# A change to a kernel

A Trainium2 kernel in raw Bass. Each change is traced through the code before it is run; then its result is given, and at the end why.

## The kernel

This version passes the check below. Parts that the changes do not touch are left out, as marked.

~~~python
import struct
from contextlib import ExitStack
import concourse.bass as bass
from concourse import mybir
class Steps:
    def __init__(self, eng, sem):
        self.eng, self.sem, self.base, self.count = eng, sem, 0, 0
    def done(self, instruction):
        self.add(instruction)
        self.wait()
    def add(self, instruction):
        instruction.then_inc(self.sem, 1)
        self.count += 1
        return self.count
    def until(self, count):
        self.eng.wait_ge(self.sem, self.base + count)
    def wait(self):
        self.eng.wait_ge(self.sem, self.base + self.count)
# ... lines 19 to 28 left out
def wait(eng, sem, count):
    if not isinstance(count, int) or count > 0:
        eng.wait_ge(sem, count)
def lm_tower_kernel(nc, x, pos_table, nest_table, seg_table, tok_w, w_qkv, w_out, b_out, proj,
# ... lines 33 to 36 left out
    i32 = mybir.dt.int32
# ... lines 38 to 40 left out
    AX = mybir.AxisListType
    B, S = x.shape
    P = 128
    D = tok_w.shape[1]
    SEQS = B
    TILES = B * S // P
    HEADS, DH = 8, 64
    HC = HEADS // 2
    HD = HEADS * DH
    NNEST, NSEG = nest_table.shape[0], seg_table.shape[0]
    E = w_gate.shape[1]
    E_BITS = (E - 1).bit_length()
    FF = w_one.shape[2]
    FC = FF // P
    TOP = 2
    LN_EPS, D_EPS, TOP_EPS = 1e-5, 1e-4, 0.01
    SLOT = 32
    PARTS = 3
    D_EPS_PARTS = bf16_parts(D_EPS, PARTS)
# ... lines 60 to 66 stand in the diff
    ROW = D + 2 * E
    PLACES = CHOICES + E * P + EMPTIES * P
    IDLE = 20
    HALF = SEQS // 2
    L0, L1 = HALF, SEQS - 2
# ... lines 72 to 82 stand in the diff
    assert EARLY < SUMMED_BY <= FTILES - 2 * RING and SUMMED_BY % 2 == 0
    def live(n, count=SEQS):
        return not isinstance(n, int) or 0 <= n < count
    def sequences(eng, step, body, per=None):
        for p in range(-2, L0):
            body(p, p % 2, p // 2)
        start = step.base + step.count if step else 0
        with eng.Fori(0, (L1 - L0) // 2) as i:
            if step:
                step.base, step.count = start + i * per, 0
            for a in range(2):
                body(2 * i + L0 + a, a, i + L0 // 2)
            if step:
                assert step.count == per, step.count
        if step:
            step.base, step.count = start + per * ((L1 - L0) // 2), 0
        for p in range(L1, SEQS):
            body(p, p % 2, p // 2)
# ... lines 101 to 118 left out
        def until(self, last):
            for n in range(self.next, last):
                if n == EARLY - 2 and self.known is not None:
                    self.eng.wait_ge(self.known, 2)
                if n == EARLY - 2 or (n > 0 and n % RING == 0):
                    self.experts = load_experts(self.eng, self.groups, max(n, 0) // RING)
                self.body(n, n % RING, n // RING, self.experts(n - max(n, 0) // RING * RING))
            self.next = last
        def rest(self):
            self.until(EARLY)
    def slot_tiles(eng, body, step=None, per=None, groups=None, loops=SUMMED_BY // RING - EARLY // RING):
# ... lines 130 to 148 left out
    with ctx:
        def sb(name, shape, dt=f32):
            return ctx.enter_context(nc.sbuf_tensor(name, shape, dt))
        def pb(name, shape):
            return ctx.enter_context(nc.psum_tensor(name, shape, f32))
        def sem(name):
            return ctx.enter_context(nc.semaphore(name))
        ident = sb("ident", [P, P])
        before = sb("before", [P, P], bf16)
# ... lines 158 to 197 left out
        qkv_table = sb("qkv_table", [TR, 3, HD], bf16)
# ... lines 199 to 206 left out
        seg_count = sb("seg_count", [B, S], i32)
        seg_int = sb("seg_int", [B, S], i32)
        segments = sb("segments", [B, S], bf16)
        row_of = sb("row_of", [TR, 2 * (HALF * S + P)], bf16)
        one_hot = sb("one_hot", [TR, 2, P + S], bf16)
        change = sb("change", [TR, 2, S], bf16)
# ... lines 213 to 221 stand in the diff
        d_inv = sb("d_inv", [P, HEADS])
        heads_out = sb("heads_out", [P, 2, HD])
        oT = sb("oT", [P, 2, HC, P])
        h = sb("h", [P, TILES, D])
        stats2 = sb("stats2", [P, 2, 6])
# ... lines 227 to 231 left out
        top_id = sb("top_id", [P, 2, E], u32)
# ... lines 233 to 239 left out
        last_weight = sb("last_weight", [P, 2, TOP])
        last_chosen_w = sb("last_chosen_w", [P, 2, TOP, E])
# ... lines 242 to 244 left out
        weight = sb("weight", [P, 2, TOP])
        next_row = sb("next_row", [P, E])
        row_at = sb("row_at", [P, 2, E])
        row_id = sb("row_id", [P, 3, 2, TOP], i32)
        tiles_to = sb("tiles_to", [P, E])
# ... lines 250 to 257 stand in the diff
        counts = sb("counts", [P, 2 * E])
        taken_to = sb("taken_to", [P, E])
        taken = sb("taken", [P, E])
        shared = sb("shared", [P, E])
# ... lines 262 to 275 stand in the diff
        slot_rows = spent[:, 0:RING * ROW].rearrange("p (a r) -> p a r", a=RING)
        y = heads_out[:, :, :].rearrange("p a c -> p (a c)")[:, 0:RING * D].rearrange("p (a d) -> p a d", a=RING)
# ... lines 278 to 297 stand in the diff
        ps_oy = pb("ps_oy", [P, HD])
        ps_ln = pb("ps_ln", [P, HD])
        ps_ctx = ps_qT[:, 0:HC * (DH + 1)].rearrange("p (c d) -> p c d", c=HC)
        heads = ps_out[:, :, 0:HC * (DH + 1)].rearrange("p r (c d) -> p r c d", c=HC)
# ... lines 302 to 308 stand in the diff
        s_tok = sem("tokens_in")
# ... lines 310 to 319 left out
        s_vec = sem("vector_chain")
# ... lines 321 to 332 left out
        s_tab_out = sem("qkv_tables_split")
# ... lines 334 to 340 left out
        s_emb = sem("embedding_done")
# ... lines 342 to 350 stand in the diff
        s_oT, s_oTr = sem("oT_done"), sem("oT_ready")
        s_y, s_h2 = sem("y_done"), sem("h2_ready")
        s_mom2 = sem("moments2_ready")
# ... lines 354 to 375 left out
        s_down, s_yb = sem("down_done"), sem("y_biased_ready")
# ... lines 377 to 383 stand in the diff
        s_out = sem("out_written")
# ... lines 385 to 397 left out
        def read_sum(eng, n):
# ... lines 399 to 404 left out
            for k in range(TOP):
                eng.dma_start(y_sum[:, k, at, :], y_at[k][:, at, :]).then_inc(s_read[c], 16)
        def write_summed(eng, c):
            eng.wait_ge(s_sum, c + 1)
            write(eng, c * Y_TILES, c * Y_TILES + Y_TILES, h[:, c * Y_TILES:c * Y_TILES + Y_TILES, :])
        def read_last(eng, k):
            landed(eng, FTILES)
            eng.wait_ge(s_sum, Y_LAST)
# ... lines 413 to 422 left out
        def weighed(eng, p):
            if isinstance(p, int) and p in LAST:
                eng.wait_ge(s_last_weighed, p - LAST[0] + 1)
            else:
                wait(eng, s_weighed, p + 1)
# ... lines 428 to 431 left out
        def _(sp):
# ... lines 433 to 448 left out
            for j, first, last, done in ((0, 0, 2 * HEAD_SEQS, s_row_head), (0, 2 * HEAD_SEQS, B, s_row),
                                         (1, 0, B, s_row)):
                at = j * (HALF * S + P) + P + first * P
                for r in range(PARTS):
                    sp.dma_start(row_of[SLOT * r:SLOT * r + SLOT, at:at + (last - first) * P],
                                 ids_dram[:, j, first:last, :].rearrange("(k o) b s -> k o (b s)", o=1)
                                 .to_broadcast([2, SLOT // 2, (last - first) * P])).then_inc(done, 16)
# ... lines 456 to 469 left out
            for a in range(2):
                sp.wait_ge(s_slots[a], 16 * 2 * TOP * EARLY_SEQS // 2)
            for n in range(RING):
                sp.dma_start(slot_rows[:, n, :], slots_dram[bass.ds(firsts[n], P), :]).then_inc(s_slot[n], 16)
            def load_ahead(n, a, i, experts):
# ... lines 475 to 478 left out
                elif isinstance(n, int) and n >= 0:
                    sp.wait_ge(s_meta, min(n + 1, FTILES))
# ... lines 481 to 484 left out
            for e in range(E):
                early.until(EARLY - RING - E + e)
                pad(sp, e)
            early.until(EARLY - RING)
# ... lines 489 to 491 left out
            for a in range(2):
# ... lines 493 to 502 stand in the diff
        def _(pool):
# ... lines 504 to 530 left out
            for a in range(2):
                nc.gpsimd.memset(v_ones[:, a, :, DH:DH + 1], 1.0).then_inc(s_ones, 1)
# ... lines 533 to 555 left out
            def take_wait():
                step.wait()
                step.add(nc.gpsimd.tensor_tensor(spare[:, :], minus_half[:, :], ln_eps[:, :], ALU.add))
            def scale(p, a):
# ... lines 560 to 562 left out
                if first:
                    pool.wait_ge(s_mom, p + 3)
                    wait(pool, s_vo, 2 * p + 2)
                if second_norm:
                    pool.wait_ge(s_mom2, p)
                    wait(pool, s_xhat2, p - 2)
# ... lines 569 to 594 left out
            def scatter(p, a, first=0, last=2 * TOP):
                pool.wait_ge(s_id, p + 1)
                take_wait()
                for j, k in [(n // TOP, n % TOP) for n in range(first, last)]:
                    nc.gpsimd.indirect_dma_start(
                        slots_dram[:, :], bass.IndirectOffsetOnAxis(row_id[:, place_of(p, a), j, k:k + 1], 0),
                        rows[:, place_of(p, a), j, :], None)\
                        .then_inc(s_late[a] if isinstance(p, int) and p >= EARLY_SEQS else s_slots[a], 16)
            def sequence(p, a, half):
# ... lines 604 to 607 left out
                if isinstance(p, int) and p == 1:
                    make_padding()
                scale(p, a)
            sequences(pool, step, sequence, 24)
            def place_y(n, a, i, experts):
                if not live(n, FTILES):
                    return
                pool.wait_ge(s_yr, n + 1)
                pool.sem_inc(s_turn, 1)
# ... lines 617 to 631 stand in the diff
            weigh(q, q % 2)
            pool.wait_ge(s_weighed, q + 1)
            scatter(q, q % 2)
            scale(SEQS, 0)
            for n in range(2 * TOP):
# ... lines 637 to 639 left out
            for n in range(2 * TOP):
# ... lines 641 to 646 left out
        def _(act):
# ... lines 648 to 650 left out
            for r in range(2):
                act.dma_start(proj_diag[DH * r:DH * r + DH, DH * r:DH * r + DH], proj[:, :]).then_inc(s_att_w, 16)
            act.dma_start(out_rows[:, :], w_out[:, :]).then_inc(s_att_w, 16)
            act.dma_start(gate_w[:, :], w_gate[:, :]).then_inc(s_gate_w, 16)
            act.dma_start(gate_b[:, :], b_gate.rearrange("(o d) -> o d", o=1).to_broadcast([P, E])).then_inc(s_gate_w, 16)
            def table_mid(n):
                act.wait_ge(s_tab_one, n + 1)
                nc.scalar.activation(qkv_table[0:2 * SLOT, n, :], rest_one[:, n, :], ACT.Copy).then_inc(s_tab_mid, 1)
            def table_low(n):
                act.wait_ge(s_tab_two, n + 1)
                nc.scalar.activation(qkv_table[0:SLOT, n, :], rest_two[:, n, :], ACT.Copy).then_inc(s_tab_out, 1)
            act.wait_ge(s_t1, 1)
            nc.scalar.activation(rows_T[:, :], ps_q[:, 0:2 * P + 2 * TR], ACT.Copy).then_inc(s_t1c, 1)
            act.wait_ge(s_t1, 2)
            nc.scalar.activation(proj_T[:, :], ps_k[:, 0:P], ACT.Copy).then_inc(s_t1c, 1)
# ... lines 666 to 668 left out
            nc.scalar.activation(w_in[:, 0, :], ps_out[:, 0, :], ACT.Copy, scale=DH ** -0.5).then_inc(s_w_in, 1)
            act.wait_ge(s_wT, 2)
            nc.scalar.activation(w_in[:, 1, :], ps_out[:, 1, :], ACT.Copy).then_inc(s_w_in, 1)
            act.wait_ge(s_tab, 1)
            nc.scalar.activation(qkv_table[:, 0, :], ps_oy[0:TR, :], ACT.Copy).then_inc(s_tab_hi, 1)
            act.wait_ge(s_wT, 3)
            nc.scalar.activation(w_in[:, 2, :], ps_v[:, :], ACT.Copy).then_inc(s_w_in, 1)
            act.wait_ge(s_tab, 2)
            nc.scalar.activation(qkv_table[:, 1, :], ps_qT[0:TR, :], ACT.Copy).then_inc(s_tab_hi, 1)
# ... lines 678 to 682 left out
            nc.scalar.activation(qkv_table[:, 2, :], ps_out[0:TR, 0, :], ACT.Copy).then_inc(s_tab_hi, 1)
# ... lines 684 to 698 stand in the diff
                nc.scalar.activation(v_ones[:, a, :, 0:DH], ps_v[:, :].rearrange("p (h d) -> p h d", h=HEADS),
                                     ACT.Copy, scale=rstd[:, b, a:a + 1]).then_inc(s_vo, 1)
            def qT_copy(t, a):
                act.wait_ge(s_qT, t + 1)
                wait(act, s_o, t - 1)
                nc.scalar.activation(qT[:, a, :, :], ps_qT[:, :], ACT.Copy).then_inc(s_qTr, 1)
            def context_copy(t, a):
                act.wait_ge(s_c, t + 1)
                nc.scalar.activation(context[:, a, :, :], ps_ctx, ACT.Copy).then_inc(s_cr, 1)
# ... lines 708 to 713 left out
            def normalize_second(p, a):
                act.wait_ge(s_norm, p + 4)
                for k in range(2):
                    last = nc.scalar.activation(rows[:, place_of(p, a), k, 0:D],
                                                h[:, span(2 * p + k, 1), :].rearrange("p o d -> p (o d)"),
                                                ACT.Identity, bias=shift2[:, 1 - a, k:k + 1],
                                                scale=rstd[:, 1 - a, 2 + k:3 + k])
                last.then_inc(s_xhat2, 1)
            def exps_of(p):
                act.wait_ge(s_below, p + 1)
                weighed(act, p - 1)
                nc.scalar.activation(exps[:, :, :], below[:, :, :], ACT.Exp).then_inc(s_exps, 1)
            def sequence(p, a, half):
                for j in range(2):
                    t = 2 * p + j
                    np_, nb = (p, a) if j == 0 else (p + 1, 1 - a)
                    more = live(t + 1, TILES)
                    if j == 1 and live(p - 2):
                        wait(act, s_slots[a], 16 * 2 * TOP * (half - 1))
                        normalize_second(p - 2, a)
# ... lines 734 to 740 stand in the diff
                    if j == 0 and live(p - 3):
                        exps_of(p - 3)
                    if j == 1 and live(p - 2):
                        x2T_copy(p - 2, a)
# ... lines 745 to 751 stand in the diff
            exps_of(SEQS - 3)
# ... lines 753 to 755 left out
            def slot_tile(n, a, i, experts):
                if live(n + 1, FTILES):
                    act.wait_ge(s_sT, n + 2)
                    nc.scalar.activation(sT[:, (a + 1) % 2, :], ps_slot[:, 0:P], ACT.Copy).then_inc(s_sTr, 1)
                if live(n, FTILES):
                    act.wait_ge(s_up[0], n + 1)
                    wait(act, s_down, n - 1)
# ... lines 763 to 766 left out
                if live(n - 2, FTILES):
# ... lines 768 to 771 left out
                    nc.scalar.activation(y[:, b, :], y_biased[:, b % 2, :], ACT.Copy,
                                         scale=slot_w[:, b, :]).then_inc(s_yr, 1)
# ... lines 774 to 778 left out
            act.wait_ge(s_late[0], 16 * 2 * TOP)
# ... lines 780 to 795 left out
        def _(dve):
# ... lines 797 to 810 left out
            nc.vector.tensor_tensor(tok_c[:, :, :], tok_rows[:, :, :], tok_mean[:, :, None].to_broadcast([P, 3, D]),
                                    ALU.subtract).then_inc(s_tok_c, 1)
# ... lines 813 to 842 left out
            def hot(p, a):
                wait(dve, s_emb, p - 1)
# ... lines 845 to 847 left out
            def change_of(p, a):
                dve.wait_ge(s_hot, p + 1)
                wait(dve, s_v, 2 * p - 2)
# ... lines 851 to 856 left out
            def moments_of(a, st, first, out_sem):
                for j in range(2):
                    last = nc.vector.bn_aggr(moments[:, a, first + j, :], st[:, j, :])
                last.then_inc(out_sem, 1)
            def embed(p, a):
                dve.wait_ge(s_emb, p + 1)
# ... lines 863 to 878 stand in the diff
            def divide(t, a):
                nc.vector.tensor_tensor(
                    heads_out[:, a, :].rearrange("p (c r d) -> p r c d", r=2, c=HC), heads[:, :, :, 0:DH],
                    d_inv[:, :].rearrange("p (r c) -> p r c", r=2)[:, :, :, None].to_broadcast([P, 2, HC, DH]),
                    ALU.mult).then_inc(s_or, 1)
            def residual(t):
                dve.wait_ge(s_y, t + 1)
                at = h[:, span(t, 1), :].rearrange("p o d -> p (o d)")
                nc.vector.tensor_tensor(at, ps_oy[:, 0:D], at, ALU.add).then_inc(s_h2, 1)
            def read_logits(p):
                dve.wait_ge(s_lg, p + 1)
                nc.vector.tensor_tensor(logits[:, :, :], ps_ln[:, 0:2 * E].rearrange("p (j e) -> p j e", j=2),
                                        gate_b[:, None, :].to_broadcast([P, 2, E]), ALU.add).then_inc(s_lgr, 1)
# ... lines 892 to 899 left out
            def below_top(p):
                wait(dve, s_exps, p)
                nc.vector.tensor_tensor(below[:, :, :], top[:, :, :], top[:, :, 0:1].to_broadcast([P, 2, E]),
                                        ALU.subtract).then_inc(s_below, 1)
            def choose(p):
                weighed(dve, p - 1)
                return step.add(nc.vector.tensor_tensor(
                    chosen[:, :, :, :], expert_id[:, None, None, :].to_broadcast([P, 2, TOP, E]),
                    top_id[:, :, 0:TOP, None].to_broadcast([P, 2, TOP, E]), ALU.is_equal))
            def mark():
                nc.vector.tensor_tensor(mask[:, :, :], chosen[:, :, 0, :], chosen[:, :, 1, :], ALU.add)\
                    .then_inc(s_mask, 1)
            def read_ranks(p):
                dve.wait_ge(s_rank, p + 1)
                return step.add(nc.vector.tensor_tensor(row_at[:, :, :], ps_ln[:, 0:2 * E].rearrange("p (j e) -> p j e", j=2),
                                                 next_row[:, None, :].to_broadcast([P, 2, E]), ALU.add))
# ... lines 916 to 918 left out
            def rows_of_choices():
                return step.add(nc.vector.tensor_tensor(chosen_at[:, :, :, :], chosen[:, :, :, :],
                                                 row_at[:, :, None, :].to_broadcast([P, 2, TOP, E]), ALU.mult))
            def give_rows(p, a):
# ... lines 923 to 958 stand in the diff
                    hot(p + 2, a)
                if choice:
                    located = rows_of_choices()
                if live(t - 1, TILES):
                    residual(t - 1)
                if choice:
                    step.until(located)
# ... lines 966 to 997 stand in the diff
                wait(dve, s_norm, p + 1)
                step.wait()
                if live(p):
                    residual(t - 1)
                if live(p - 2):
                    found = find_top()
                if live(p + 2):
                    moments_of(a, stats, 0, s_mom)
                if live(p - 2):
                    step.until(found)
# ... lines 1008 to 1024 left out
            def ranks(p, a):
                read_ranks(p)
                step.wait()
                move_next_row()
                rows_of_choices()
                step.wait()
                give_rows(p, a)
            def gates(p):
# ... lines 1033 to 1035 left out
                step.wait()
                find_top_ids()
                below_top(p)
                step.wait()
                choose(p)
                step.wait()
# ... lines 1042 to 1057 left out
            def words_of(first, last):
                count = last - first
                step.done(nc.vector.tensor_tensor(digits[:, 0:count, :], by_group[:, first:last, :],
                                                  digit[:, None, :].to_broadcast([P, count, RING]), ALU.mult))
                step.done(nc.vector.tensor_reduce(group_f[:, 0:count], digits[:, 0:count, :], AX.X, ALU.add))
                step.done(nc.vector.scalar_tensor_tensor(group_f[:, 0:count], by_group[:, first + 1:last + 1, 0],
                                                         float(E ** RING), group_f[:, 0:count], ALU.mult, ALU.add))
                nc.vector.scalar_tensor_tensor(group_experts[:, first:last], by_group[:, first + 1:last + 1, 1],
                                               float(E ** (RING + 1)), group_f[:, 0:count], ALU.mult, ALU.add)\
                    .then_inc(s_groups, 1)
            def tiles_up_to(which):
# ... lines 1069 to 1071 left out
                step.wait()
# ... lines 1073 to 1113 left out
            def later_tiles():
                experts_of(later_to, 2 * E, LATER)
                nc.vector.tensor_tensor(tile_row[:, EARLY:FTILES], first_f[:, 0:LATER], later_row[:, :], ALU.add)\
                    .then_inc(s_tiles, 1)
            def later_words():
                step.done(nc.vector.tensor_scalar(second_list[:, :], expert_f[:, 0:LATER], float(E), -float(E),
                                                  ALU.is_ge, ALU.mult))
                step.done(nc.vector.tensor_tensor(expert_f[:, 0:LATER], expert_f[:, 0:LATER], second_list[:, :], ALU.add))
# ... lines 1122 to 1128 stand in the diff
                    last_rest_of_qkv(2)
                if isinstance(p, int) and p == L1:
                    early_counts()
                if isinstance(p, int) and p == L1 + 1:
# ... lines 1133 to 1136 left out
                if isinstance(p, int) and p == L1:
                    early_tiles()
            dve.wait_ge(s_row_gap, 2)
            dve.wait_ge(s_row_head, 16 * PARTS)
# ... lines 1141 to 1147 stand in the diff
            step.wait()
            mark()
# ... lines 1150 to 1152 left out
            def slot_tile(n, a, i, experts):
                if live(n, FTILES):
                    dve.wait_ge(s_up[1], n + 1)
                    wait(dve, s_down, n - 1)
# ... lines 1157 to 1166 left out
                if live(n + 1, FTILES):
                    wait(dve, s_yb, n - 1)
                    nc.vector.tensor_copy(w2_tile[:, (a + 1) % 3, :], w2_all[:, :, :].rearrange("p e d -> p (e d)")
                                          [:, bass.ds(experts[1] * ((FC + 1) * D), (FC + 1) * D)]).then_inc(s_w2, 1)
                if live(n + 2, FTILES):
                    nc.vector.tensor_copy(w1_tile[:, (a + 2) % 3, :], w1_all[:, bass.ds(experts[2] * FF, FF)])\
                        .then_inc(s_w1, 1)
                if live(n - 1, FTILES):
                    dve.wait_ge(s_down, n)
# ... lines 1176 to 1189 stand in the diff
            early.until(2)
            ranks(SEQS - 3, 1)
            early.until(3)
            dve.wait_ge(s_h2, TILES)
            stats_of(SEQS - 1, stats2)
            step.wait()
            moments_of(0, stats2, 2, s_mom2)
# ... lines 1197 to 1213 left out
            later_tiles()
            early.until(25)
# ... lines 1216 to 1221 stand in the diff
                step.done(nc.vector.tensor_tensor(y_last[:, 0, at, :], y_last[:, 0, at, :], y_last[:, 1, at, :], ALU.add))
                nc.vector.tensor_tensor(y_last[:, 0, at, :], y_last[:, 0, at, :],
                                        h[:, SUMMED + c * Y_TILES:SUMMED + c * Y_TILES + Y_TILES, :], ALU.add)\
                    .then_inc(s_tot, 1)
        @block.tensor
        def _(pe):
# ... lines 1228 to 1232 left out
            idn = ident[:, :]
# ... lines 1234 to 1236 left out
            nc.tensor.transpose(ps_q[:, 2 * P + TR:2 * P + 2 * TR], seg_rows[:, :], ident[0:TR, 0:TR]).then_inc(s_t1, 1)
            pe.wait_ge(s_att_w, 16 * ATT_DMAS)
            nc.tensor.transpose(ps_k[:, 0:P], proj_diag[:, :], idn).then_inc(s_t1, 1)
# ... lines 1240 to 1252 left out
            def table_product(n, ps):
                pe.wait_ge(s_w_in, n + 1)
                nc.tensor.matmul(ps, zT[:, 0:TR], w_in[:, n, :], start=True, stop=True).then_inc(s_tab, 1)
            def position_product(n, j, ps, stop):
                return nc.tensor.matmul(ps, zT[:, TR + j * P:TR + j * P + P], w_in[:, n, :], start=True, stop=stop,
                                        skip_group_check=not stop)
            pe.wait_ge(s_zTc, 1)
            table_product(0, ps_oy[0:TR, :])
            for c in range(HC):
# ... lines 1262 to 1269 stand in the diff
            for a in range(2):
                last = nc.tensor.matmul(ps_ln[:, D + a * D:2 * D + a * D], rows_T[:, a * P:a * P + P], tok_rows[:, 0, :],
                                        start=True, stop=True)
            last.then_inc(s_wT, 1)
            position_product(2, 0, ps_v[:, :], False)
            pe.wait_ge(s_tab_out, 2)
            for c in range(HC):
                last = nc.tensor.transpose(ps_qT[:, c * P:c * P + P], out_rows[:, c * P:c * P + P], idn)
# ... lines 1278 to 1281 left out
            def embed(p, a):
# ... lines 1283 to 1285 left out
                else:
                    wait(pe, s_h, p)
                for j in range(2):
# ... lines 1289 to 1331 stand in the diff
                wait(pe, s_or, t)
                for r in range(2):
                    nc.tensor.matmul(heads[:, r, :, DH], part_ones[:, :], eps_parts[:, :], start=True, stop=False,
                                     skip_group_check=True)
                pe.wait_ge(s_cr, t + 1)
                for c in range(HC):
                    for r in range(2):
                        at = slice(DH * r, DH * r + DH)
                        last = nc.tensor.matmul(heads[:, r, c, :], qT[at, a, c, :], context[at, a, c, :], start=False,
                                                stop=(c == HC - 1), skip_group_check=True)
                last.then_inc(s_o, 1)
            def o_transpose(t, a):
                pe.wait_ge(s_or, t + 1)
                wait(pe, s_h2, t)
# ... lines 1346 to 1379 left out
            def sequence(p, a, half):
                for j in range(2):
                    t = 2 * p + j
                    na, nj = (a, 1) if j == 0 else (1 - a, 0)
                    more = live(t + 1, TILES)
# ... lines 1385 to 1394 stand in the diff
                        o_transpose(t - 1, 1 - j)
# ... lines 1396 to 1401 left out
                    if more:
# ... lines 1403 to 1408 left out
            def slot_tile(n, a, i, experts):
                if live(n + 1, FTILES):
                    b = (a + 1) % RING
                    pe.wait_ge(s_slot[b], 16 * (i + 1 if b == a + 1 else i + 2))
                    wait(pe, s_sTr, n + 1)
                    nc.tensor.transpose(ps_slot[:, 0:P], slot_rows[:, b, 0:D], idn).then_inc(s_sT, 1)
                if live(n, FTILES):
                    pe.wait_ge(s_sTr, n + 1)
                    pe.wait_ge(s_w1, n + 1)
                    for half in range(2):
                        wait(pe, s_hid[half], n - 1)
# ... lines 1420 to 1424 left out
                if live(n - 1, FTILES):
# ... lines 1426 to 1429 left out
                    wait(pe, s_yb, n - 2)
# ... lines 1431 to 1435 left out
            nc.tensor.transpose(ps_b1, b1_rows[:, :], ident[0:E * FC, 0:E * FC]).then_inc(s_b1, 1)
# ... lines 1437 to 1444 left out
            pe.wait_ge(s_h2, TILES)
# ... lines 1446 to 1478 left out
~~~

## The check

Each version is built for the chip and then run in the instruction-level simulator with its race detector on. The run must end, and the outputs must be finite and agree with the reference within bounds. A version can fail by a data race, a semaphore race, a deadlock, NaN or inf, wrong values, a read of memory that it has not written, or a refusal by the build. The simulator fills memory that was never written with NaN and refuses most reads of bytes that still belong to an earlier tile.

## Change 1, to the kernel above

~~~diff
--- before.py
+++ after.py
@@ -60,7 +60,7 @@
     TR = SLOT * PARTS
     CHOICES = TOP * B * S
     CAP = B * S + P
-    FTILES = CHOICES // P + E
+    FTILES = (CHOICES + E * (P - 1)) // P
     EMPTY = E * CAP
     EMPTIES = FTILES - CHOICES // P
     SLOTS = EMPTY + EMPTIES * P
@@ -72,11 +72,13 @@
     LAST = (SEQS - 2, SEQS - 1)
     HEAD_SEQS = 2
     RING = 6
+    GROUPS = -(-FTILES // RING)
     DIGITS = RING + 2
     assert DIGITS * E_BITS <= 24
     EARLY_SEQS = L1 - 2
     EARLY = 6 * RING
     LATER = FTILES - EARLY
+    LISTED = max(EARLY, LATER)
     assert TOP * EARLY_SEQS * S // P - E + 1 >= EARLY
     SUMMED = 2 * EARLY_SEQS
     SUMMED_BY = TOP * EARLY_SEQS * S // P + E
@@ -213,9 +215,8 @@
         stats = sb("stats", [P, 2, 6])
         moments = sb("moments", [P, 2, 4, 2])
         rstd = sb("rstd", [P, 2, 4])
-        qk_max = sb("qk_max", [P, 2, HEADS])
-        q_prime = sb("q_prime", [P, 2, HD])
-        k_prime = sb("k_prime", [P, 2, HD])
+        qk_max = sb("qk_max", [P, 2 * HEADS])
+        qk_prime = sb("qk_prime", [P, 2, 2, HD])
         v_ones = sb("v_ones", [P, 2, HEADS, DH + 1])
         context = sb("context", [P, 2, HC, DH + 1])
         qT = sb("qT", [P, 2, HC, P])
@@ -250,8 +251,8 @@
         shift_at = sb("shift_at", [P, 2 * E + 1])
         shift_by = sb("shift_by", [P, 2 * E])
         no_tiles = sb("no_tiles", [P, 2 * E])
-        past = sb("past", [P, LATER, 2 * E])
-        past_by = sb("past_by", [P, LATER, 2 * E])
+        past = sb("past", [P, LISTED, 2 * E])
+        past_by = sb("past_by", [P, LISTED, 2 * E])
         rows_of = sb("rows_of", [P, 2, E])
         rows_of_up = sb("rows_of_up", [P, 2, E], i32)
         tiles_by = sb("tiles_by", [P, 2, E], i32)
@@ -262,14 +263,14 @@
         later_at = sb("later_at", [P, 2 * E + 1])
         later_to = sb("later_to", [P, 2 * E])
         later_row = sb("later_row", [P, LATER])
-        expert_f = sb("expert_f", [P, LATER])
+        expert_f = sb("expert_f", [P, LISTED])
         second_list = sb("second_list", [P, LATER])
-        first_f = sb("first_f", [P, LATER])
-        tile_expert = sb("tile_expert", [P, FTILES + RING])
+        first_f = sb("first_f", [P, LISTED])
+        tile_expert = sb("tile_expert", [P, GROUPS * RING + RING])
         digit = sb("digit", [P, RING])
-        digits = sb("digits", [P, FTILES // RING, RING])
-        group_f = sb("group_f", [P, FTILES // RING])
-        group_experts = sb("group_experts", [P, FTILES // RING], i32)
+        digits = sb("digits", [P, GROUPS, RING])
+        group_f = sb("group_f", [P, GROUPS])
+        group_experts = sb("group_experts", [P, GROUPS], i32)
         tile_row = sb("tile_row", [P, FTILES], i32)
         pad_at = sb("pad_at", [P, E], i32)
         spent = qkv_rows[:, :, :].rearrange("p a c -> p (a c)")
@@ -278,20 +279,21 @@
         sT = sb("sT", [P, 2, P])
         w1_tile = sb("w1_tile", [P, 3, FF])
         w2_tile = sb("w2_tile", [P, 3, (FC + 1) * D])
-        hT = k_prime[:, :, :].rearrange("p a (c t) -> p a c t", c=FC)
+        hT = qk_prime[:, 0, :, :].rearrange("p a (c t) -> p a c t", c=FC)
         y_biased = spent[:, RING * ROW:RING * ROW + 2 * D].rearrange("p (a d) -> p a d", a=2)
         slot_w = sb("slot_w", [P, RING, 1])
         place = sb("place", [P, RING, 1], i32)
         Y_TILES = 4
         Y_LAST = (TILES - SUMMED) // Y_TILES
         Y_SUMS = SUMMED // Y_TILES
+        SUM_FROM, SUM_EVERY = SUMMED_BY + 5, 3
         y_sum = sb("y_sum", [P, TOP, SUMMED, D])
         y_last = y_sum[:, :, 0:TILES - SUMMED, :]
         rest = y_sum[0:2 * SLOT, :, :, :].rearrange("p k t d -> p (k t d)")[:, 0:6 * HD]
         rest_one = rest[0:2 * SLOT, 0:3 * HD].rearrange("p (n c) -> p n c", n=3)
         rest_two = rest[0:SLOT, 3 * HD:6 * HD].rearrange("p (n c) -> p n c", n=3)
-        ps_q = pb("ps_q", [P, HD])
-        ps_k = pb("ps_k", [P, HD])
+        ps_qk = pb("ps_qk", [P, 2, HD])
+        ps_q, ps_k = ps_qk[:, 0, :], ps_qk[:, 1, :]
         ps_v = pb("ps_v", [P, HD])
         ps_qT = pb("ps_qT", [P, HD])
         ps_out = pb("ps_out", [P, 2, HD])
@@ -302,7 +304,7 @@
         ps_slot, ps_y = ps_qT, (ps_oy, ps_v)
         ps_b1 = ps_q[:, 0:E * FC]
         BLOCKS = (range(FC - 1), range(FC - 1, FC))
-        ps_up = ((ps_q[:, :], ps_k[:, :]), (ps_out[:, 0, :], ps_out[:, 1, :]))
+        ps_up = ((ps_q, ps_k), (ps_out[:, 0, :], ps_out[:, 1, :]))
         ids_dram = nc.dram_tensor("ids_dram", [2, 2, B, P], bf16)
         slots_dram = nc.dram_tensor("slots_dram", [SLOTS, ROW], f32)
         y_dram = nc.dram_tensor("y_dram", [PLACES, D], f32)
@@ -342,9 +344,9 @@
         s_h = sem("h_ready")
         s_mom, s_norm = sem("moments_ready"), sem("norm_scales_ready")
         s_change = sem("one_hot_change_ready")
-        s_q, s_k, s_v = sem("q_done"), sem("k_done"), sem("v_done")
-        s_qs, s_ks = sem("q_shifted"), sem("k_shifted")
-        s_qp, s_kp, s_vo = sem("q_prime_ready"), sem("k_prime_ready"), sem("v_ready")
+        s_qk, s_v = sem("q_and_k_done"), sem("v_done")
+        s_qks = sem("q_and_k_shifted")
+        s_qkp, s_vo = sem("q_and_k_prime_ready"), sem("v_ready")
         s_c, s_cr = sem("context_done"), sem("context_ready")
         s_qT, s_qTr = sem("qT_done"), sem("qT_ready")
         s_o, s_or = sem("out_done"), sem("heads_out_ready")
@@ -377,7 +379,7 @@
         s_meta, s_yr = sem("slot_weights_ready"), sem("y_ready")
         s_placed = [sem(f"y_in_dram{a}") for a in range(RING)]
         s_read = [sem(f"y_in{c}") for c in range(Y_SUMS)]
-        s_both, s_sum = sem("both_y_added"), sem("y_added_to_h")
+        s_first, s_sum = sem("first_y_added_to_h"), sem("both_y_added_to_h")
         s_back = [sem(f"last_y_in{c}") for c in range(Y_LAST)]
         s_tot = sem("last_totals_ready")
         s_turn = sem("turns_to_place")
@@ -493,10 +495,11 @@
                 sp.wait_ge(s_late[a], 16 * 2 * TOP * (SEQS - EARLY_SEQS) // 2)
             early.rest()
             slot_tiles(sp, load_ahead)
-            for c in range(Y_SUMS - 1):
+            for c in range(Y_LAST):
                 write_summed(sp, c)
             read_last(sp, 0)
-            write_summed(sp, Y_SUMS - 1)
+            for c in range(Y_LAST, Y_SUMS):
+                write_summed(sp, c)
             write_last(sp, 1)
             sp.wait_ge(s_out, 16 * (Y_SUMS + Y_LAST))
         @block.gpsimd
@@ -617,15 +620,6 @@
                 nc.gpsimd.indirect_dma_start(
                     y_dram[:, :], bass.IndirectOffsetOnAxis(place[:, a, :], 0),
                     y[:, a, :], None).then_inc(s_placed[a], 16)
-                if isinstance(n, int) and n % 2 == 0:
-                    add_both((n - SUMMED_BY) // 2 - 1)
-            def add_both(c):
-                if not live(c, Y_SUMS):
-                    return
-                pool.wait_ge(s_read[c], 16 * TOP)
-                at = slice(c * Y_TILES, c * Y_TILES + Y_TILES)
-                nc.gpsimd.tensor_tensor(y_sum[:, 0, at, :], y_sum[:, 0, at, :], y_sum[:, 1, at, :], ALU.add)\
-                    .then_inc(s_both, 1)
             early = EarlyTiles(pool, place_y)
             early.load()
             q = SEQS - 3
@@ -684,15 +678,11 @@
             table_mid(2)
             act.wait_ge(s_out_T, 1)
             nc.scalar.activation(out_w[:, :, :], ps_qT[:, :], ACT.Copy).then_inc(s_out_w, 1)
-            def q_exp(t, p, b, a):
+            def qk_exp(t, p, b, a):
                 act.wait_ge(s_norm, p + 1)
-                act.wait_ge(s_qs, t + 1)
-                nc.scalar.activation(q_prime[:, a, :], q_prime[:, a, :], ACT.Exp, scale=rstd[:, b, a:a + 1])\
-                    .then_inc(s_qp, 1)
-            def k_exp(t, b, a):
-                act.wait_ge(s_ks, t + 1)
-                nc.scalar.activation(k_prime[:, a, :], k_prime[:, a, :], ACT.Exp, scale=rstd[:, b, a:a + 1])\
-                    .then_inc(s_kp, 1)
+                act.wait_ge(s_qks, t + 1)
+                nc.scalar.activation(qk_prime[:, a, :, :], qk_prime[:, a, :, :], ACT.Exp, scale=rstd[:, b, a:a + 1])\
+                    .then_inc(s_qkp, 1)
             def v_copy(t, b, a):
                 act.wait_ge(s_v, t + 1)
                 wait(act, s_c, t - 1)
@@ -734,7 +724,7 @@
                     if live(p):
                         context_copy(t, j)
                     if more:
-                        q_exp(t + 1, np_, nb, 1 - j)
+                        qk_exp(t + 1, np_, nb, 1 - j)
                         if isinstance(t, int) and t == -1:
                             table_low(2)
                         v_copy(t + 1, nb, 1 - j)
@@ -745,7 +735,6 @@
                     if live(t - 1, TILES):
                         oT_copy(t - 1, 1 - j)
                     if more:
-                        k_exp(t + 1, nb, 1 - j)
                         qT_copy(t + 1, 1 - j)
             act.wait_ge(s_ones, 2)
             sequences(act, None, sequence)
@@ -863,16 +852,16 @@
                 half = 0 if isinstance(p, int) and p < HALF else 1
                 nc.vector.tensor_tensor(h[:, span(2 * p, 2), :], ps_ln[:, 0:S].rearrange("p (a d) -> p a d", a=2),
                                         pos_part[:, half:half + 1, :].to_broadcast([P, 2, D]), ALU.add).then_inc(s_h, 1)
-            def head_max(t, ps, n, done_sem):
-                dve.wait_ge(done_sem, t + 1)
-                return step.add(nc.vector.tensor_reduce(qk_max[:, n, :], ps[:, :].rearrange("p (h f) -> p h f", h=HEADS),
-                                                 AX.X, ALU.max))
-            def subtract_max(t, a, ps, dst, n, free_sem, out_sem):
-                wait(dve, free_sem, t - 1)
-                nc.vector.tensor_tensor(dst[:, a, :].rearrange("p (h f) -> p h f", h=HEADS),
-                                        ps[:, :].rearrange("p (h f) -> p h f", h=HEADS),
-                                        qk_max[:, n, :, None].to_broadcast([P, HEADS, DH]),
-                                        ALU.subtract).then_inc(out_sem, 1)
+            by_head = "p n (h f) -> p (n h) f"
+            def head_max(t):
+                dve.wait_ge(s_qk, t + 1)
+                return step.add(nc.vector.tensor_reduce(qk_max[:, :], ps_qk[:, :, :].rearrange(by_head, h=HEADS), AX.X, ALU.max))
+            def subtract_max(t, a):
+                wait(dve, s_c, t - 1)
+                wait(dve, s_qT, t - 1)
+                nc.vector.tensor_tensor(qk_prime[:, a, :, :].rearrange(by_head, h=HEADS),
+                                        ps_qk[:, :, :].rearrange(by_head, h=HEADS),
+                                        qk_max[:, :, None].to_broadcast([P, 2 * HEADS, DH]), ALU.subtract).then_inc(s_qks, 1)
             def invert(t):
                 dve.wait_ge(s_o, t + 1)
                 return step.add(nc.vector.reciprocal(d_inv[:, :].rearrange("p (r c) -> p r c", r=2), heads[:, :, :, DH]))
@@ -923,36 +912,29 @@
                 nc.vector.tensor_reduce(row_id[:, place_of(p, a), :, :], chosen_at[:, :, :, :], AX.X, ALU.max).then_inc(s_id, 1)
             def even(p, a):
                 t = 2 * p
-                more, q_more, choice = live(t + 1, TILES), live(t + 2, TILES), live(p - 3)
-                before_pair = step.count
-                if more:
-                    k_found = head_max(t + 1, ps_k, 1, s_k)
+                more, choice = live(t + 2, TILES), live(p - 3)
                 if choice:
-                    step.until(before_pair)
                     chose = choose(p - 3)
-                if more:
-                    step.until(k_found)
-                    subtract_max(t + 1, 1, ps_k, k_prime, 1, s_c, s_ks)
+                if live(p - 2):
+                    moments_of(1 - a, stats2, 2, s_mom2)
                 if choice:
                     step.until(chose)
                     mark()
-                if live(p - 2):
-                    moments_of(1 - a, stats2, 2, s_mom2)
-                if q_more:
-                    q_found = head_max(t + 2, ps_q, 0, s_q)
+                if more:
+                    found = head_max(t + 2)
+                if live(p):
+                    inverted = invert(t)
                 if choice:
                     ranked = read_ranks(p - 3)
                 if live(p):
-                    inverted = invert(t)
+                    step.until(inverted)
+                    divide(t, 0)
+                if more:
+                    step.until(found)
+                    subtract_max(t + 2, 0)
                 if choice:
                     step.until(ranked)
                     move_next_row()
-                if q_more:
-                    step.until(q_found)
-                    subtract_max(t + 2, 0, ps_q, q_prime, 0, s_qT, s_qs)
-                if live(p):
-                    step.until(inverted)
-                    divide(t, 0)
                 if isinstance(p, int) and p + 2 == HEAD_SEQS:
                     dve.wait_ge(s_row, 2 * 16 * PARTS)
                 if live(p + 2):
@@ -966,32 +948,25 @@
                     give_rows(p - 3, 1 - a)
             def odd(p, a):
                 t = 2 * p + 1
-                more, q_more = live(t + 1, TILES), live(t + 2, TILES)
+                more = live(t + 2, TILES)
                 if live(p - 1):
                     dve.wait_ge(s_h2, 2 * p)
-                if more:
-                    k_found = head_max(t + 1, ps_k, 1, s_k)
-                if live(p - 1):
                     stats_of(p - 1, stats2)
                 if more:
-                    step.until(k_found)
-                    subtract_max(t + 1, 0, ps_k, k_prime, 1, s_c, s_ks)
-                if q_more:
-                    q_found = head_max(t + 2, ps_q, 0, s_q)
+                    found = head_max(t + 2)
                 if live(p + 2):
                     embed(p + 2, a)
-                if live(p + 2):
                     dve.wait_ge(s_h, p + 3)
                     change_of(p + 2, a)
                     stats_of(p + 2, stats)
                 if live(p):
                     inverted = invert(t)
-                if q_more:
-                    step.until(q_found)
-                    subtract_max(t + 2, 1, ps_q, q_prime, 0, s_qT, s_qs)
                 if live(p):
                     step.until(inverted)
                     divide(t, 1)
+                if more:
+                    step.until(found)
+                    subtract_max(t + 2, 1)
                 if live(p - 2):
                     read_logits(p - 2)
                     dve.wait_ge(s_lgr, p - 1)
@@ -1122,7 +1097,7 @@
                 step.done(nc.vector.tensor_scalar(tile_expert[:, EARLY:FTILES], expert_f[:, 0:LATER], float(E - 1), None,
                                                   ALU.min))
                 dve.wait_ge(s_groups, 1)
-                words_of(EARLY // RING - 1, FTILES // RING)
+                words_of(EARLY // RING - 1, GROUPS)
             def sequence(p, a, half):
                 even(p, a)
                 if isinstance(p, int) and p == -1:
@@ -1141,7 +1116,7 @@
             dve.wait_ge(s_gate_w, 16 * GATE_DMAS)
             dve.wait_ge(s_const, 1)
             early = EarlyTiles(dve, None, group_experts, s_groups)
-            sequences(dve, step, sequence, 26)
+            sequences(dve, step, sequence, 22)
             step.wait()
             choose(SEQS - 3)
             moments_of(1, stats2, 2, s_mom2)
@@ -1176,14 +1151,18 @@
                     wait(dve, s_yr, n - 2)
                     nc.vector.tensor_tensor(y_biased[:, (a - 1) % 2, :], ps_y[(a - 1) % 2][:, 0:D],
                                             w2_tile[:, (a - 1) % 3, FC * D:], ALU.add).then_inc(s_yb, 1)
-                if isinstance(n, int) and n % 2 == 1:
-                    add_sum((n - SUMMED_BY - 1) // 2 - 3)
-            def add_sum(c):
-                if not live(c, Y_SUMS):
-                    return
-                dve.wait_ge(s_both, c + 1)
+                if isinstance(n, int) and n >= SUM_FROM and (n - SUM_FROM) % SUM_EVERY == 0:
+                    add = (n - SUM_FROM) // SUM_EVERY
+                    if add < TOP * Y_LAST:
+                        add_y(add // TOP, add % TOP)
+            def add_y(c, k):
+                if k == 0:
+                    dve.wait_ge(s_read[c], 16 * TOP)
+                else:
+                    dve.wait_ge(s_first, c + 1)
                 at = slice(c * Y_TILES, c * Y_TILES + Y_TILES)
-                nc.vector.tensor_tensor(h[:, at, :], h[:, at, :], y_sum[:, 0, at, :], ALU.add).then_inc(s_sum, 1)
+                nc.vector.tensor_tensor(h[:, at, :], h[:, at, :], y_sum[:, k, at, :], ALU.add)\
+                    .then_inc(s_first if k == 0 else s_sum, 1)
             early.body = slot_tile
             early.until(1)
             residual(TILES - 1)
@@ -1216,6 +1195,10 @@
             later_words()
             early.rest()
             slot_tiles(dve, slot_tile, groups=group_experts)
+            for c in range(Y_LAST, Y_SUMS, 2):
+                for k in range(TOP):
+                    add_y(c, k)
+                    add_y(c + 1, k)
             for c in range(Y_LAST):
                 at = slice(c * Y_TILES, c * Y_TILES + Y_TILES)
                 dve.wait_ge(s_back[c], 16 * TOP)
@@ -1262,8 +1245,8 @@
                 last = nc.tensor.transpose(ps_v[:, c * P:c * P + P], qkv_rows[:, 2 * HC + c, :], idn)
             last.then_inc(s_wT, 1)
             table_product(1, ps_qT[0:TR, :])
-            position_product(0, 0, ps_q[:, :], False)
-            position_product(1, 0, ps_k[:, :], False)
+            position_product(0, 0, ps_q, False)
+            position_product(1, 0, ps_k, False)
             table_product(2, ps_out[0:TR, 0, :])
             nc.tensor.matmul(ps_ln[0:TR, 0:D], nest_T, tok_rows[:, 1, :], start=True, stop=False)
             nc.tensor.matmul(ps_ln[0:TR, 0:D], seg_T, tok_rows[:, 2, :], start=False, stop=True)
@@ -1289,43 +1272,39 @@
                     last = nc.tensor.matmul(ps_ln[:, j * D:j * D + D], one_hot[:, a, P + j * P:2 * P + j * P],
                                             table[:, 0, :], start=True, stop=True)
                 last.then_inc(s_emb, 1)
-            def product(n, ps, t, a, j, out_sem):
+            def product(n, ps, t, a, j):
                 if isinstance(t, int) and t == B:
-                    position_product(n, 1, ps[:, :], False)
+                    position_product(n, 1, ps, False)
                 last = isinstance(t, int) and t % B == B - 1
-                nc.tensor.matmul(ps[:, :], change[:, a, j * P:j * P + P], qkv_table[:, n, :], start=False, stop=last, skip_group_check=True)\
-                    .then_inc(out_sem, 1)
-            def q_product(t, p, a, j):
+                return nc.tensor.matmul(ps, change[:, a, j * P:j * P + P], qkv_table[:, n, :], start=False, stop=last,
+                                        skip_group_check=True)
+            def qk_product(t, p, a, j):
                 pe.wait_ge(s_change, p + 1)
-                wait(pe, s_qs, t)
-                if isinstance(t, int) and t == 0:
-                    pe.wait_ge(s_tab_out, 1)
-                product(0, ps_q, t, a, j, s_q)
-            def k_product(t, a, j):
-                wait(pe, s_ks, t)
+                wait(pe, s_qks, t)
                 if isinstance(t, int) and t == 0:
                     pe.wait_ge(s_tab_out, 2)
-                product(1, ps_k, t, a, j, s_k)
+                product(0, ps_q, t, a, j)
+                product(1, ps_k, t, a, j).then_inc(s_qk, 1)
             def v_product(t, a, j):
                 wait(pe, s_vo, t)
                 if isinstance(t, int) and t == 0:
                     pe.wait_ge(s_tab_out, 3)
-                product(2, ps_v, t, a, j, s_v)
+                product(2, ps_v[:, :], t, a, j).then_inc(s_v, 1)
             def q_transpose(t, a):
-                pe.wait_ge(s_qp, t + 1)
+                pe.wait_ge(s_qkp, t + 1)
                 if isinstance(t, int) and t == 0:
                     pe.wait_ge(s_out_w, 1)
                 wait(pe, s_cr, t)
                 for c in range(HC):
-                    last = nc.tensor.transpose(ps_qT[:, c * P:c * P + P], q_prime[:, a, c * P:c * P + P], idn)
+                    last = nc.tensor.transpose(ps_qT[:, c * P:c * P + P], qk_prime[:, a, 0, c * P:c * P + P], idn)
                 last.then_inc(s_qT, 1)
             def context_product(t, a):
-                pe.wait_ge(s_kp, t + 1)
+                pe.wait_ge(s_qkp, t + 1)
                 pe.wait_ge(s_vo, t + 1)
                 pe.wait_ge(s_qTr, t + 1)
                 for n in range(HEADS):
                     r = DH * (n % 2)
-                    last = nc.tensor.matmul(ps_ctx[r:r + DH, n // 2, :], k_prime[:, a, n * DH:n * DH + DH],
+                    last = nc.tensor.matmul(ps_ctx[r:r + DH, n // 2, :], qk_prime[:, a, 1, n * DH:n * DH + DH],
                                             v_ones[:, a, n, :], start=True, stop=True)
                 last.then_inc(s_c, 1)
             def out_product(t, a):
@@ -1385,10 +1364,9 @@
                     if live(p):
                         context_product(t, j)
                     if more:
-                        k_product(t + 1, na, nj)
                         v_product(t + 1, na, nj)
                     if live(t + 2, TILES):
-                        q_product(t + 2, p + 1, 1 - a, j)
+                        qk_product(t + 2, p + 1, 1 - a, j)
                     if j == 1 and live(p - 2):
                         x2_transpose(p - 2, a)
                     if live(t - 1, TILES):
~~~

### Trace

1. The hunks, in order.
- FTILES formula; GROUPS and LISTED are new.
- qk_max becomes [P,16]; q_prime and k_prime merge into qk_prime [P,2,2,HD].
- past, past_by, expert_f, first_f, tile_expert, digits and the group buffers are resized.
- hT moves to qk_prime[:,0]; SUM_FROM and SUM_EVERY are new; ps_q and ps_k become halves of ps_qk; ps_up follows.
- s_q/s_k, s_qs/s_ks and s_qp/s_kp become s_qk, s_qks and s_qkp; s_both becomes s_first.
- SP reorders write_summed around read_last. GpSimd loses add_both.
- ScalarE merges two exps. VectorE merges head_max and subtract_max, and reorders even and odd; `per` goes from 26 to 22.
- VectorE takes over the y adds (add_y). TensorE merges the q and k products; transpose and context product wait on s_qkp.

2. Sizes. The old word buffers used FTILES // RING. B=16, E=8 fits every printed assert and gives old FTILES 72, new (8192+1016)//128 = 71. These sizes are inferred, since the inputs are not printed. The number of tiles after rounding up each expert is at most floor((CHOICES+127E)/128), so 71 suffices. GROUPS = 12, EARLY = 36, LATER = 35, LISTED = 36. SUMMED_BY = 56 <= 71-12 = 59 holds. tile_expert stays 78 columns, and the words read columns up to 73. Who fills column 71 onwards is left out.

3. PSUM. ps_qk takes two banks in place of two; the total is 2+1+1+2+1+1 = 8. Each matmul writes `ps_q` or `ps_k`, 512 fp32, one bank. In "p n (h f) -> p (n h) f" the strides are n=512 and h=64 with eight heads, so n and h merge into one step of 64. The reduce has one PSUM input. The subtract has one PSUM tensor and one SBUF tensor. Both are legal.

4. Does the q/k ring deadlock? At half t TensorE runs context_product(t), v_product(t+1), qk_product(t+2). The last waits s_qks >= t+2, which is subtract_max(t+1), issued by VectorE one half earlier. VectorE then runs head_max(t+2) on s_qk >= t+3. subtract_max(t+2) waits s_c >= t+1 and s_qT >= t+1, so both readers of slot t%2 have finished. ScalarE's qk_exp(t+1) needs s_qks >= t+2, already given. No cycle appears in the printed order.

5. Prologue. At p=-1, j=0, qk_product(0) waits s_tab_out 2; the setup already has `pe.wait_ge(s_tab_out, 2)`. VectorE does head_max(0) and subtract_max(0) in even(-1), before `last_rest_of_qkv(2)`. ScalarE does qk_exp(0), then table_low(2), and v_product(0) waits for 3. This closes.

6. Does `per` match? Fori runs two bodies a trip. Each body loses two head_max steps (four become two), so 26-4 = 22. The assertion holds.

7. The y adds, on the inferred sizes. SUMMED = 24, TILES = 32, Y_LAST = 2, Y_SUMS = 6. Adds fall at n = 61, 64, 67, 70: (0,0), (0,1), (1,0), (1,1). After the loop come c = 2,3 and then 4,5. add_y(c,1) waits s_first >= c+1, so the h update of k=0 has landed. `eng.wait_ge(s_sum, Y_LAST)` orders the y_last overwrite after c=0,1, which are exactly the aliased eight tiles. SP writes c=0,1 before that read and c=2..5 afterwards; write_summed waits s_sum >= c+1. The issuing point of read_sum is partly left out.

8. Removed waits in even. The old code had `before_pair = step.count`, then head_max, then `step.until(before_pair)` ahead of `chose = choose(p - 3)`. That waited for every step left open by the preceding odd. The new even goes straight to `choose(p - 3)`. Is a step open there? choose reads `top_id[:, :, 0:TOP, None]`. The preceding odd(p-1) handles sequence (p-1)-2 = p-3: it runs find_top, then `step.until(found)`, and its tail is left out. find_top_ids needs find_top's result, so its natural place is that tail, after the last printed wait.

9. Could another line cover find_top_ids? The straight-line version in gates reads `find_top_ids()`, `below_top(p)`, `step.wait()`, `choose(p)`: a step wait stands between writer and reader. After the sequences comes `step.wait()` and then `choose(SEQS - 3)`, which again fits an open step at the end of odd. choose itself waits only `weighed(dve, p - 1)`; for argument p-3 that is s_weighed >= p-3, i.e. sequence p-4, which says nothing of top_id of p-3. The code between odd and the next even has no printed wait in steady trips.

10. Does the in-order queue close it? The Trainium skill's VectorE page states that the DRAIN between operations does not make a same-engine read-after-write safe and that AWS's compiler treats one as needing a semaphore. below_top may stand between writer and reader; one intervening operation was measured to remove the stale read on silicon, but that is no semaphore order for a race detector. In a middle trip p=6, odd(5) writes top_id for sequence 3 and even(6) reads it in choose(3) with no wait on its step. The first such trip is p=3.

11. Does anything else lean on the removed wait? moments_of(1-a, stats2) reads stats from odd(p-1), which has a `step.wait()` after stats_of, so it is covered. mark still waits `chose`, divide waits `inverted`, and subtract_max waits `found`. qk_max is rewritten only after the previous subtract was issued on the same queue, the old pattern for its slot.

12. Weighing. The merged products, PSUM use, counts and y sums close on printed lines. The dropped `step.until(before_pair)` leaves choose reading top_id unordered after its same-engine writer, from p=3, well before the y sums. The one unseen point is whether odd's left-out tail waits for find_top_ids; the old wait and the `step.wait()` after the loop speak against it. The forecast is a data race on top_id.

Verdict before the run: it fails with a data race (chance of passing: 24 in 100).

### Result

The version failed with a data race.

~~~text
RaceCondition: Single-core race (core 0)
READ(top_id) without proper synchronization with prior op WRITE(top_id) which is DVE instruction #115, but this READ is only synchronized with DVE instructions through #111.
Prior Instruction I-4968 : DVE MaxIndex out=[dt.uint32@top_id_set:[[16, 128], [1, 8]]] in=[dt.float32@top_set:[[16, 128], [1, 8]], dt.float32@logits_set:[[16, 128], [1, 8]]] 
Current Instruction I-4970 : DVE TensorTensor out=[dt.float32@chosen_set:[[32, 128], [1, 32]]] in=[dt.float32@expert_id_set:[[8, 128], [0, 2], [0, 2], [1, 8]], dt.uint32@top_id_set:[[16, 128], [8, 2], [1, 2], [0, 8]]] op=AluOpType.is_equal  update:S[vector_chain]++1
~~~

## Trying a fix

Step 8 found it: the message's READ, I-4970 writing `chosen`, is `choose(p - 3)`. It is covered only through DVE #111, while the MaxIndex writing `top_id` is #115. The dropped `step.until(before_pair)` must be supplied again, before `choose` and only there.

~~~diff
--- before.py
+++ after.py
@@ -915,4 +915,5 @@
                 more, choice = live(t + 2, TILES), live(p - 3)
                 if choice:
+                    step.wait()
                     chose = choose(p - 3)
                 if live(p - 2):
~~~

At that point `even` has added no step, so `step.wait()` asks for every step of the preceding `odd`, including the one that writes `top_id`, likely counted in its left-out tail. It adds no increment, so `per` stays 22, and it waits only on VectorE's own earlier work, so no deadlock cycle arises. The remaining risk is a second fault that the race hid, in the y sums or in the 71-tile padding, where lines are left out. Chance of passing: 83 in 100.

The patched version passed the check.

The run confirms that the restored order ends the reported race; the patched version was not run on a chip. The patch cures the fault and keeps the merges. `moments_of(1 - a, stats2, 2, s_mom2)` stands behind the wait, as it did behind the removed one, though it could precede it. "Only there" in the cause is too narrow: a wait at the end of `odd` would also supply the order. Calling the writer's step counted there was a guess at left-out lines.

## Why change 1 failed

The rule that decides the case is the one behind the message: a same-engine read-after-write on VectorE needs a wait or an explicit drain, and the Trainium skill's VectorE page agrees that the flush between operations does not make it safe. Before the change, the `step.until(before_pair)` behind the k `head_max` gave that order.

Chip harm is unclear, not run. Stale reads are measured for adjacent instructions, and one intervening DVE operation removed them there. The ids leave room for one instruction here. It may be `below_top`, or the MaxIndex of the other tile, since the reported one writes only eight columns of `top_id`. In the second case a writer of `top_id` stands directly before `choose`. The measurement is no guarantee for this pair either way.

The trace in hindsight. The forecast was right, by the right cause. Steps 8 to 10 decided it, and they hold.

Steps 8 and 9 placed the writer in left-out lines by inference. The message settles that it was unsynchronized. Step 10's "The first such trip is p=3" follows from `live(p - 3)`, but the message names no trip. Step 2's B=16 was inferred; the message confirms only E=8.

Step 11 closed `qk_max` on "the old pattern". The firmer line is `wait(pe, s_qks, t)`: `head_max` waits for a product that itself waited for the previous subtract. The patched version passed, so the race hid no second fault that this check reports.

To carry over. When paired VectorE operations are merged and a chain wait disappears with them, list every earlier step that wait covered, and check that each later reader on the same engine still waits for its writer's completion.
